# Where the block-index row is loaded into the statistics buffer during the prologue

A Trainium2 kernel in raw Bass, reviewed for correctness before it was run.

## The reference

~~~python
import numpy as np
import jax
import jax.numpy as jnp
def _softmax(x, axis=-1):
    return jax.nn.softmax(x, axis=axis)
def _gelu(x):
    return jax.nn.gelu(x, approximate=True)
def _silu(x):
    return jax.nn.silu(x)
def _sigmoid(x):
    return jax.nn.sigmoid(x)
def _layernorm(x, axis=-1, eps=1e-05):
    m = jnp.mean(x, axis=axis, keepdims=True)
    v = jnp.var(x, axis=axis, keepdims=True)
    return (x - m) / jnp.sqrt(v + eps)
def _scatter_add(tgt, idx, src, axis=0):
    return tgt.at[idx].add(src)
def _segment_sum(src, seg, n):
    return jax.ops.segment_sum(src, seg, n)
kernel_name = 'mk_gnn_preln_d2_gnn_r8_747c07'
def setup_inputs(seed: int=0):
    np.random.seed(seed)
    _w = jnp.asarray
    def _rec_inputs():
        import jax
        import jax.numpy as jnp
        _gk = jax.random.key(seed)
        x = -0.0005121 + 1.001 * jax.random.normal(jax.random.fold_in(_gk, 1), (12500, 64), jnp.float32)
        src = jax.random.randint(jax.random.fold_in(_gk, 2), (200000,), 0, 12500, jnp.int32)
        dst = jax.random.randint(jax.random.fold_in(_gk, 3), (200000,), 0, 12500, jnp.int32)
        _o = jnp.argsort(dst, stable=True)
        src = src[_o]
        dst = dst[_o]
        edge_attr_64 = 0.000102155 + 1.00015 * jax.random.normal(jax.random.fold_in(_gk, 11), (200000, 64), jnp.float32)
        return (x, src, dst, edge_attr_64)
    x, src, dst, edge_attr_64 = _rec_inputs()
    def _L0_gnn_setup():
        import jax, jax.numpy as jnp
        import numpy as np
        N, E, F, H, ED = (6250, 62500, 64, 4, 64)
        NEG_SLOPE = 0.2
        BN_EPS = 1e-05
        SM_EPS = 1e-16
        def gatv2_layer(x, edge_index, edge_attr, W_l, b_l, W_r, b_r, W_e, att, bias, gamma, beta):
            n = x.shape[0]
            x_l = (x @ W_l + b_l).reshape(n, H, F)
            x_r = (x @ W_r + b_r).reshape(n, H, F)
            src0, dst0 = (edge_index[0], edge_index[1])
            cnt = jax.ops.segment_sum(jnp.ones((edge_attr.shape[0],), x.dtype), dst0, num_segments=n)
            loop_attr = jax.ops.segment_sum(edge_attr, dst0, num_segments=n) / jnp.maximum(cnt, 1.0)[:, None]
            src = jnp.concatenate([src0, jnp.arange(n, dtype=src0.dtype)])
            dst = jnp.concatenate([dst0, jnp.arange(n, dtype=dst0.dtype)])
            ea = jnp.concatenate([edge_attr, loop_attr], axis=0)
            e_emb = (ea @ W_e).reshape(-1, H, F)
            m = jax.nn.leaky_relu(x_l[src] + x_r[dst] + e_emb, NEG_SLOPE)
            alpha = jnp.einsum('ehf,hf->eh', m, att)
            amax = jax.ops.segment_max(alpha, dst, num_segments=n)
            ex = jnp.exp(alpha - amax[dst])
            denom = jax.ops.segment_sum(ex, dst, num_segments=n)
            alpha = ex / (denom[dst] + SM_EPS)
            out = jax.ops.segment_sum(x_l[src] * alpha[..., None], dst, num_segments=n)
            out = out.mean(axis=1) + bias
            mu = out.mean(axis=0)
            var = out.var(axis=0)
            out = gamma * (out - mu) * jax.lax.rsqrt(var + BN_EPS) + beta
            return jax.nn.relu(out)
        key = jax.random.key(seed)
        ks = jax.random.split(key, 12)
        s = 1.0 / np.sqrt(F)
        se = 1.0 / np.sqrt(ED)
        return {'x': jax.random.normal(ks[0], (N, F), jnp.float32), 'edge_index': jax.random.randint(ks[1], (2, E), 0, N, jnp.int32), 'edge_attr': jax.random.normal(ks[2], (E, ED), jnp.float32), 'W_l': jax.random.normal(ks[3], (F, H * F), jnp.float32) * s, 'b_l': jnp.zeros((H * F,), jnp.float32), 'W_r': jax.random.normal(ks[4], (F, H * F), jnp.float32) * s, 'b_r': jnp.zeros((H * F,), jnp.float32), 'W_e': jax.random.normal(ks[5], (ED, H * F), jnp.float32) * se, 'att': jax.random.normal(ks[6], (H, F), jnp.float32) * s, 'bias': jnp.zeros((F,), jnp.float32), 'gamma': jnp.ones((F,), jnp.float32), 'beta': jnp.zeros((F,), jnp.float32)}
    _L0_gnn_all = _L0_gnn_setup()
    _L0_gnn_in = {k: v for k, v in _L0_gnn_all.items() if k in ('W_l', 'b_l', 'W_r', 'b_r', 'W_e', 'att', 'bias', 'gamma', 'beta')}
    del _L0_gnn_all
    def _L1_gnn_setup():
        import jax, jax.numpy as jnp
        import numpy as np
        N_NODES = 12500
        N_EDGES = 150000
        DIM_IN = 64
        DIM_OUT = 64
        key = jax.random.key(seed)
        k_x, k_e, k_wl, k_wr = jax.random.split(key, 4)
        x = jax.random.normal(k_x, (N_NODES, DIM_IN), dtype=jnp.float32)
        edge_index = jax.random.randint(k_e, (2, N_EDGES), 0, N_NODES, dtype=jnp.int64)
        scale = 1.0 / np.sqrt(DIM_IN)
        w_l = jax.random.uniform(k_wl, (DIM_OUT, DIM_IN), dtype=jnp.float32, minval=-scale, maxval=scale)
        w_r = jax.random.uniform(k_wr, (DIM_OUT, DIM_IN), dtype=jnp.float32, minval=-scale, maxval=scale)
        b = jnp.zeros((DIM_OUT,), dtype=jnp.float32)
        return {'x': x, 'edge_index': edge_index, 'w_l': w_l, 'w_r': w_r, 'b': b}
    _L1_gnn_all = _L1_gnn_setup()
    _L1_gnn_in = {k: v for k, v in _L1_gnn_all.items() if k in ('w_l', 'w_r', 'b')}
    del _L1_gnn_all
    return {'x': x, 'src': src, 'dst': dst, 'edge_attr_64': edge_attr_64, 'L0_gnn_W_l': _L0_gnn_in['W_l'], 'L0_gnn_b_l': _L0_gnn_in['b_l'], 'L0_gnn_W_r': _L0_gnn_in['W_r'], 'L0_gnn_b_r': _L0_gnn_in['b_r'], 'L0_gnn_W_e': _L0_gnn_in['W_e'], 'L0_gnn_att': _L0_gnn_in['att'], 'L0_gnn_bias': _L0_gnn_in['bias'], 'L0_gnn_gamma': _L0_gnn_in['gamma'], 'L0_gnn_beta': _L0_gnn_in['beta'], 'L1_gnn_w_l': _L1_gnn_in['w_l'], 'L1_gnn_w_r': _L1_gnn_in['w_r'], 'L1_gnn_b': _L1_gnn_in['b']}
def reference(x, src, dst, edge_attr_64, L0_gnn_W_l, L0_gnn_b_l, L0_gnn_W_r, L0_gnn_b_r, L0_gnn_W_e, L0_gnn_att, L0_gnn_bias, L0_gnn_gamma, L0_gnn_beta, L1_gnn_w_l, L1_gnn_w_r, L1_gnn_b):
    import jax
    import jax.numpy as jnp
    def _L0_gnn_ref(x, edge_index, edge_attr, W_l, b_l, W_r, b_r, W_e, att, bias, gamma, beta):
        import jax, jax.numpy as jnp
        import numpy as np
        N, E, F, H, ED = (6250, 62500, 64, 4, 64)
        NEG_SLOPE = 0.2
        BN_EPS = 1e-05
        SM_EPS = 1e-16
        def gatv2_layer(x, edge_index, edge_attr, W_l, b_l, W_r, b_r, W_e, att, bias, gamma, beta):
            n = x.shape[0]
            x_l = (x @ W_l + b_l).reshape(n, H, F)
            x_r = (x @ W_r + b_r).reshape(n, H, F)
            src0, dst0 = (edge_index[0], edge_index[1])
            cnt = jax.ops.segment_sum(jnp.ones((edge_attr.shape[0],), x.dtype), dst0, num_segments=n)
            loop_attr = jax.ops.segment_sum(edge_attr, dst0, num_segments=n) / jnp.maximum(cnt, 1.0)[:, None]
            src = jnp.concatenate([src0, jnp.arange(n, dtype=src0.dtype)])
            dst = jnp.concatenate([dst0, jnp.arange(n, dtype=dst0.dtype)])
            ea = jnp.concatenate([edge_attr, loop_attr], axis=0)
            e_emb = (ea @ W_e).reshape(-1, H, F)
            m = jax.nn.leaky_relu(x_l[src] + x_r[dst] + e_emb, NEG_SLOPE)
            alpha = jnp.einsum('ehf,hf->eh', m, att)
            amax = jax.ops.segment_max(alpha, dst, num_segments=n)
            ex = jnp.exp(alpha - amax[dst])
            denom = jax.ops.segment_sum(ex, dst, num_segments=n)
            alpha = ex / (denom[dst] + SM_EPS)
            out = jax.ops.segment_sum(x_l[src] * alpha[..., None], dst, num_segments=n)
            out = out.mean(axis=1) + bias
            mu = out.mean(axis=0)
            var = out.var(axis=0)
            out = gamma * (out - mu) * jax.lax.rsqrt(var + BN_EPS) + beta
            return jax.nn.relu(out)
        return gatv2_layer(x, edge_index, edge_attr, W_l, b_l, W_r, b_r, W_e, att, bias, gamma, beta)
    def _L1_gnn_ref(x, edge_index, w_l, w_r, b):
        import jax, jax.numpy as jnp
        import numpy as np
        N_NODES = 12500
        N_EDGES = 150000
        DIM_IN = 64
        DIM_OUT = 64
        src = edge_index[0]
        dst = edge_index[1]
        n = x.shape[0]
        msgs = x[src]
        summed = jax.ops.segment_sum(msgs, dst, num_segments=n)
        deg = jax.ops.segment_sum(jnp.ones((msgs.shape[0],), dtype=x.dtype), dst, num_segments=n)
        mean_aggr = summed / jnp.maximum(deg, 1.0)[:, None]
        out = mean_aggr @ w_l.T + x @ w_r.T + b
        return out
    edge_index = jnp.stack([src, dst])
    h = jnp.maximum(_layernorm(x, axis=-1), 0.0)
    x = x + _L0_gnn_ref(h, edge_index, edge_attr_64, L0_gnn_W_l, L0_gnn_b_l, L0_gnn_W_r, L0_gnn_b_r, L0_gnn_W_e, L0_gnn_att, L0_gnn_bias, L0_gnn_gamma, L0_gnn_beta)
    h = jnp.maximum(_layernorm(x, axis=-1), 0.0)
    x = x + _L1_gnn_ref(h, edge_index, L1_gnn_w_l, L1_gnn_w_r, L1_gnn_b)
    return x
_drawn_inputs = setup_inputs
def setup_inputs(seed=0):
    import zlib
    import numpy as np
    out = dict(_drawn_inputs(seed))
    spreads = {'L0_gnn_b_l': (0.0, 0.463),
     'L0_gnn_b_r': (0.0, 0.458),
     'L0_gnn_bias': (0.0, 0.8),
     'L0_gnn_gamma': (1.0, 0.2),
     'L0_gnn_beta': (0.0, 0.1),
     'L1_gnn_b': (0.0, 0.1)}
    factors = {}
    for name, (base, spread) in spreads.items():
        noise = np.random.default_rng([zlib.crc32(name.encode()), seed]).standard_normal(out[name].shape)
        drawn = base * np.exp(spread * noise) if base else spread * noise
        out[name] = jnp.asarray(drawn.astype(out[name].dtype))
    for name, factor in factors.items():
        out[name] = (out[name] * factor).astype(out[name].dtype)
    return out
~~~

## The kernel before

This version failed with a data race:

~~~text
RaceCondition: Single-core race (core 0)
WRITE(sm) without proper synchronization with prior op READ(sm) which is DVE instruction #31, but this WRITE is only synchronized with DVE instructions through #28. The current op is SDMA packets on HWDGE queue of SP (qSPDynamicHW) engines 0 (#17 on engine 0).
Prior Instruction I-233 : DVE TensorTensor wait:S[sv]>=30 out=[dt.float32@AL_set:[[6656, 128], [1, 3136]]] in=[dt.float32@BIG_set:[[32656, 128], [1, 3136]], dt.float32@sm_set+784:[[1666, 128], [1, 49], [0, 64]]] op=AluOpType.subtract  update:S[sv]++1
Current Instruction I-227 :  SP DMACopy wait:S[d8]>=48 out=[dt.int32@sm_set:[[1666, 1], [1, 1664]]] in=[dt.int32@tabD_set:[[1664, 1], [1, 1664]]] queue=qSPDynamicHW mode=Copy oob_is_err=True cce_op=AluOpType.bypass single_packet=False ant_dge_precooked=True  update:S[d8]+=16
~~~

Parts that the change does not touch are left out, as marked.

~~~python
import numpy as np
N, E, F, H = 12500, 200000, 64, 4
NB = 98
NP = NB * 128
NT = 1563
NS = 1664
G = 128
NIT = NS // G
NHALF = NS // 16
WC = 66
MC = H * WC
AC = 329
CH = NS * 128 // 32
BIGNEG = -1.0e30
def build(nc, x, src_t, dst_t, dfirst, ea, w_l, b_l, w_r, b_r, w_e, rep, bias, v_l, v_r, cst, trow, out):
    import concourse.bass as bass
    from concourse import mybir
    f32, bf16, i32 = mybir.dt.float32, mybir.dt.bfloat16, mybir.dt.int32
    ALU, ACT, AX = mybir.AluOpType, mybir.ActivationFunctionType, mybir.AxisListType
    ds = bass.ds
    V, A, P, Q, S = nc.vector, nc.scalar, nc.tensor, nc.gpsimd, nc.sync
    def sb(name, shape, dt=f32):
        return nc.alloc_sbuf_tensor(name, shape, dt).ap()
    def dram(name, shape, dt=f32):
        return nc.dram_tensor(name, shape, dt, kind="Internal").ap()
    BIG = sb("BIG", [128, 26000 + NS * 4])
    AL = sb("AL", [128, NS * 4])
    LM = BIG[:, 26000:26000 + NS * 4]
    X0, SCR = BIG[:, 0:NB * F], BIG[:, NB * F:2 * NB * F]
    def tab(k):
        return BIG[:, 2 * NB * F + 16 + k * NS:2 * NB * F + 16 + (k + 1) * NS]
    X = AL[:, 0:NB * F]
    C = sb("C", [128, 128 + 128 + 13 + 2 + 13])
    ident, iota, sidx, padm = C[:, 0:128], C[:, 128:256], C[:, 256:269], C[:, 269:270]
    pidx, below = C[:, 270:271], C[:, 271:284]
    ring2 = BIG[:, NB * MC:NB * MC + 4096].rearrange("p (s t f) -> p s t f", t=2, f=F)
    sT1 = BIG[:, NB * MC + 4096:NB * MC + 4096 + NS + 64].bitcast(i32)
    R = sb("R", [128, 16, AC])
    Rf = R.rearrange("p s c -> p (s c)")
    Wr = Rf[:, 0:2 * MC].rearrange("p (t c) -> p t c", c=MC)
    Wz = sb("Wz", [128, MC])
    Wzs = sb("Wzs", [128, MC])
    Wb = BIG[0:1, 32070:32070 + 2 * MC].rearrange("p (t c) -> p t c", c=MC)
    a8 = sb("a8", [128, MC])
    REP = sb("REP", [128, 256 + 192])
    Wl2 = sb("Wl2", [128, 2, F])
    allone = sb("allone", [128, 128])
    ones = allone[0:1, :]
    ZR = sb("ZR", [128, 4096])
    zall = ZR[:, 0:2048].rearrange("p (s t f) -> p s t f", t=2, f=F)
    zring = ZR.rearrange("p (s t f) -> p s t f", t=2, f=F)
    zo = Rf[:, 528:1040].rearrange("p (t c) -> p t c", c=256)
    tmp = sb("tmp", [128, MC])
    oh = ZR[:, 2048:4096].rearrange("p (q s n) -> p q s n", q=4, n=128)
    mS = sb("mS", [128, 4, 16], i32)
    mR = sb("mR", [128, 4, 16])
    alq = sb("alq", [128, 2, 64])
    lmS = sb("lmS", [128, 4, 64])
    sm = sb("sm", [128, 17, NB])
    bT = sm.rearrange("p k b -> p (k b)")[0:1, 0:NS].bitcast(i32)
    sc2 = sb("sc2", [128, 3])
    rc = sb("rc", [128, NB])
    rbf_ = Rf[:, 1040:1040 + 12 * AC]
    rb = rbf_.rearrange("p (s c) -> p s c", c=AC)
    rB = rbf_[:, 0:2048].bitcast(bf16).rearrange("p (h s e) -> p h s e", h=2, e=128)
    ohT = rbf_[:, 2048:3072].rearrange("p (q s n) -> p q s n", q=2, n=128)
    hw = rbf_[:, 0:2048].rearrange("p (g h f) -> p g h f", h=4, f=F)
    PS = nc.alloc_psum_tensor("PS", [128, 8, 512], f32).ap()
    hD = dram("hD", [NP, F])
    h2D = dram("h2D", [NP, F])
    keyD = dram("keyD", [1, NS * 128 + 2])
    relF = dram("relF", [128, NS + 32])
    relD = dram("relD", [NHALF + 1, 16 * 128], bf16)
    tabD = dram("tabD", [3, NS], i32)
    zD = dram("zD", [NS // 4, 128, 8 * F])
    lmD = dram("lmD", [128, (NHALF + 2) * 64])
    class Tick:
        def __init__(self, name):
            self.s, self.n = nc.alloc_semaphore(name), 0
        def on(self, ins, k=1):
            ins.then_inc(self.s, k)
            self.n += k
            return ins
        def wait(self, *engines):
            for e in engines:
                e.wait_ge(self.s, self.n)
    class Flow:
        def __init__(self, name):
            self.s, self.n, self.eng = nc.alloc_semaphore(name), 0, None
        def take(self, eng, k=1):
            assert self.eng in (None, eng)
            self.eng = eng
            self.n += k
            eng.wait_ge(self.s, self.n)
        def close(self):
            if self.n:
                self.eng.wait_ge(self.s, self.n).then_inc(self.s, -self.n)
            self.n, self.eng = 0, None
    def take1(eng, sem):
        eng.wait_ge(sem, 1).then_inc(sem, -1)
    def close(*flows):
        for f in flows:
            f.close()
    sv, sa, sp, sg = Tick("sv"), Tick("sa"), Tick("sp"), Tick("sg")
    nsem = [0]
    def dsem():
        nsem[0] += 1
        return Tick(f"d{nsem[0]}")
    def dma(eng, o, i, t):
        t.on(eng.dma_start(o, i), 16)
    def v(ins):
        sv.on(ins)
        sv.wait(V)
    def barrier():
        nc.all_engine_barrier()
    def bc(ap, shape):
        return ap.to_broadcast(shape)
    dW, dC, dX, dT = dsem(), dsem(), dsem(), dsem()
    X03, X3 = (t.rearrange("p (b f) -> p b f", f=F) for t in (X0, X))
    dF, TR = tab(0)[0:1, 0:NT].bitcast(i32), tab(1)[0:1, 0:NT]
    dma(A, dF, dfirst, dT)
    dma(S, TR, trow, dT)
    dma(A, C, cst, dC)
    dma(A, X03, x.rearrange("(b p) f -> p b f", p=128), dX)
    def by_head(t, rows):
        return t[rows, :].rearrange("p (h c) -> p h c", c=WC)
    Wz4 = by_head(Wz, slice(0, 128))
    Wr4 = Wr.rearrange("p t (h c) -> p t h c", c=WC)
    a84 = by_head(a8, slice(0, 128))
    Wb4 = Wb.rearrange("p t (h c) -> p t h c", c=WC)
    dma(S, REP, rep, dW)
    dma(S, Wz4[0:64, :, 0:F], w_l.rearrange("k (h f) -> k h f", f=F), dW)
    dma(S, Wz4[64:128, :, 0:F], w_e.rearrange("k (h f) -> k h f", f=F), dW)
    sg.on(Q.memset(Wr, 0.0))
    sg.wait(S)
    for t in range(2):
        dma(S, Wr4[64 * t:64 * t + 64, t, :, 0:F], w_r.rearrange("k (h f) -> k h f", f=F), dW)
    dma(S, Wb4[:, 0, :, 0:F], b_l.rearrange("(o h f) -> o h f", o=1, f=F), dW)
    dma(S, Wb4[:, 1, :, 0:F], b_r.rearrange("(o h f) -> o h f", o=1, f=F), dW)
    for h in range(H):
        dma(S, Wl2[(h % 2) * 64:(h % 2) * 64 + 64, h // 2, :], w_l[:, h * F:(h + 1) * F], dW)
    sg.on(Q.memset(allone, 1.0))
    ONE = tab(5)[:, 0:225]
    sg.on(Q.memset(ONE, 1.0))
    sg.on(Q.memset(a84[:, :, 64:65], 1.0))
    sg.on(Q.memset(a84[:, :, 65:66], -1.0))
    sg.on(Q.memset(sT1[:, NS:NS + 64], 0))
    pad = sc2[0:1, 2:3]
    sg.on(Q.memset(pad, -5.0))
    dK = dsem()
    sg.wait(S)
    dma(S, keyD[:, 0:1], pad, dK)
    dma(S, keyD[:, NS * 128 + 1:NS * 128 + 2], pad, dK)
    CMP = tab(4)[:, 0:225]
    dT.wait(V)
    dC.wait(V, P, A)
    prow, fbi = tab(3)[0:1, 0:NT], tab(2)[0:1, 0:NT].bitcast(i32)
    v(V.tensor_scalar(fbi, dF, 7, None, ALU.arith_shift_right))
    v(V.tensor_tensor(prow, fbi, TR, ALU.add))
    v(V.memset(prow[:, 0:1], 0.0))
    sv.wait(P)
    sg.wait(P)
    TB = PS[:, 0:4, :].rearrange("p k c -> p (k c)")
    for c in range(4):
        w = min(512, NT - 512 * c)
        sp.on(P.matmul(TB[:, 512 * c:512 * c + w], ones, prow[:, 512 * c:512 * c + w], start=True, stop=True))
    sp.wait(V)
    sg.wait(V)
    cnt, bst, b128, eoff, bcl = (sm[:, i, 0:13] for i in range(11, 16))
    for k in range(13):
        lo, hi = max(0, 128 * k - 97), min(NT, 128 * k + 128)
        sv.on(V.scalar_tensor_tensor(CMP[:, 0:hi - lo], TB[:, lo:hi], sidx[:, k:k + 1], ONE[:, 0:hi - lo],
                                     ALU.is_le, ALU.mult, accum_out=cnt[:, k:k + 1]))
        sv.wait(V)
    v(V.tensor_tensor(cnt, cnt, below, ALU.add))
    tI, tI3, slot = sb("tI", [128, 3, 13], i32), sb("tI3", [128, 13], i32), sm[:, 6, 0:13]
    v(V.tensor_copy(tI[:, 0, :], cnt))
    sv.wait(Q)
    dGs, dG, dB = dsem(), dsem(), dsem()
    sI = tab(6).bitcast(i32).rearrange("p (k e) -> p k e", e=128)
    dI = tab(7).bitcast(i32).rearrange("p (k e) -> p k e", e=128)
    for o, t, d in ((sI, src_t, dGs), (dI, dst_t, dG)):
        for k in range(13):
            d.on(Q.indirect_dma_start(o[:, k, :], None, t, bass.IndirectOffsetOnAxis(tI[:, 0, k:k + 1], 0)), 16)
    v(V.tensor_tensor(bst, sidx, cnt, ALU.subtract))
    v(V.tensor_scalar(b128, bst, 128.0, None, ALU.mult))
    v(V.tensor_scalar(bcl, bst, float(NB - 1), None, ALU.min))
    v(V.tensor_scalar(eoff, cnt, 128.0, None, ALU.mult))
    v(V.tensor_copy(tI[:, 1, :], bcl))
    v(V.tensor_copy(tI[:, 2, :], eoff))
    v(V.tensor_scalar(tI3, tI[:, 0, :], 127, None, ALU.bitwise_and))
    v(V.tensor_copy(slot, tI3))
    v(V.tensor_scalar(slot, slot, float(F), None, ALU.mult))
    v(V.tensor_copy(tI3, slot))
    sv.wait(S)
    with nc.allow_non_contiguous_dma(reason="three small tables, once"):
        for r, t in enumerate((tI[:, 1, :], tI[:, 2, :], tI3)):
            dma(S, tabD[r, :].rearrange("(k p) -> p k", p=128), t, dB)
    dB.wait(S)
    dma(S, bT, tabD[0:1, :], dB)
    halves = slice(0, NB // 2), slice(NB // 2, NB)
    def squared(to, frm):
        sv.wait(A)
        sa.on(A.activation(to, frm, ACT.Square))
        return sa.n
    def layernorm_relu(xin, hout, s3, t0, to, t):
        mean, var, rstd = sm[:, t0, :], sm[:, t0 + 1, :], sm[:, t0 + 2, :]
        to, full, there = to.rearrange("(b p) f -> p b f", p=128), [128, NB // 2, F], []
        for b in halves:
            v(V.tensor_reduce(mean[:, b], xin[:, b], AX.X, ALU.add))
            v(V.tensor_scalar(mean[:, b], mean[:, b], 1.0 / F, None, ALU.mult))
            v(V.tensor_tensor(hout[:, b], xin[:, b], bc(mean[:, b].unsqueeze(2), full), ALU.subtract))
            there.append(squared(s3[:, b], hout[:, b]))
        for k, b in enumerate(halves):
            V.wait_ge(sa.s, there[k])
            v(V.tensor_reduce(var[:, b], s3[:, b], AX.X, ALU.add))
            v(V.tensor_scalar(var[:, b], var[:, b], 1.0 / F, 1e-5, ALU.mult, ALU.add))
            sv.wait(A)
            sa.on(A.activation(var[:, b], var[:, b], ACT.Sqrt))
            there[k] = sa.n
        for k, b in enumerate(halves):
            V.wait_ge(sa.s, there[k])
            v(V.reciprocal(rstd[:, b], var[:, b]))
            v(V.scalar_tensor_tensor(hout[:, b], hout[:, b], 0.0, bc(rstd[:, b].unsqueeze(2), full), ALU.max, ALU.mult))
            sv.wait(S)
            dma(S, to[:, b], hout[:, b], t)
    dX.wait(V)
    H0 = AL[:, 0:NB * F]
    H03 = H0.rearrange("p (b f) -> p b f", f=F)
    dH = dsem()
    layernorm_relu(X03, H03, SCR.rearrange("p (b f) -> p b f", f=F), 8, hD, dH)
    SF = tab(5)
    dGs.wait(A)
    sv.wait(A)
    sa.on(A.copy(SF, tab(6).bitcast(i32)))
    sa.wait(P)
    for k in range(13):
        sp.on(P.transpose(PS[:, 4 + k // 4, (k % 4) * 128:(k % 4) * 128 + 128], SF[:, k * 128:k * 128 + 128], ident))
    sp.wait(A)
    sg.wait(A)
    for q in range(4):
        w = min(512, NS - 512 * q)
        sa.on(A.copy(sT1[:, 512 * q:512 * q + w], PS[:, 4 + q, 0:w]))
    sa.wait(A, P)
    i1_rdy = Flow("i1_rdy")
    for half in range(4):
        A.copy(mS[:, half, :], sT1[:, 16 * half:16 * half + 16]).then_inc(i1_rdy.s, 1)
    dW.wait(V, P)
    sg.wait(V)
    lin = sm[:, 5, 0:4]
    prod = tmp[:, 0:256].rearrange("p (h f) -> p h f", f=F)
    attv = REP[:, 0:256].rearrange("p (h f) -> p h f", f=F)
    def extend(w4, n):
        v(V.tensor_tensor(prod[n], w4[:, :, 0:F], attv[n], ALU.mult))
        v(V.tensor_reduce(lin[n], prod[n], AX.X, ALU.add))
        v(V.tensor_scalar(w4[:, :, 64], lin[n], 0.2, None, ALU.mult))
        v(V.tensor_scalar(w4[:, :, 65], lin[n], -0.2, None, ALU.mult))
    v(V.tensor_scalar(a84[:, :, 0:F], attv, 0.8, None, ALU.mult))
    v(V.tensor_tensor(Wb4[:, 0, :, 0:F], Wb4[:, 0, :, 0:F], Wb4[:, 1, :, 0:F], ALU.add))
    extend(Wz4, slice(0, 128))
    for t in range(2):
        extend(Wr4[64 * t:64 * t + 64, t], slice(64 * t, 64 * t + 64))
    extend(Wb4[:, 0, :, :], slice(0, 1))
    v(V.tensor_copy(Wzs, Wz))
    v(V.tensor_tensor(Wzs[0:64, :], Wzs[0:64, :], Wr[0:64, 0, :], ALU.add))
    v(V.tensor_scalar(Wl2, Wl2, 0.25, None, ALU.mult))
    sv.wait(P)
    sp.on(P.matmul(PS[:, 4, 0:MC], ones, Wb[:, 0, :], start=True, stop=True))
    sp.wait(V)
    v(V.tensor_copy(tmp, PS[:, 4, 0:MC]))
    dG.wait(V)
    DFf, RELf, V1, V2, MR = tab(1), tab(2), tab(3), tab(4), tab(6)
    RB = tab(0)[:, 0:NS // 2].bitcast(bf16)
    REL, DF = (t.rearrange("p (k e) -> p k e", e=128) for t in (RELf, DFf))
    v(V.tensor_copy(DFf, tab(7).bitcast(i32)))
    for k in range(13):
        sv.on(V.tensor_scalar(REL[:, k, :], DF[:, k, :], b128[:, k:k + 1], None, ALU.subtract))
    sv.wait(V, P)
    for k in range(13):
        sp.on(P.transpose(PS[:, k // 4, (k % 4) * 128:(k % 4) * 128 + 128], RELf[:, k * 128:k * 128 + 128], ident))
    v(V.tensor_copy(RB, RELf))
    sv.wait(S)
    dM = dsem()
    dma(S, relD[0:NHALF].rearrange("(k a) (b e) -> (a b) k e", a=8, e=128), RB.rearrange("p (k e) -> p k e", e=128), dM)
    dma(S, relD[NHALF:NHALF + 1].rearrange("a (b e) -> (a b) e", e=128), RB[0:16, 0:128], dM)
    rel_there = dM.n
    v(V.tensor_scalar(V1, RELf, 0.0, None, ALU.is_ge))
    v(V.scalar_tensor_tensor(V2, RELf, 127.0, V1, ALU.is_le, ALU.mult))
    v(V.scalar_tensor_tensor(V1, DFf, 1.0, V2, ALU.add, ALU.mult))
    v(V.tensor_scalar(V2, V1, -1.0, None, ALU.add))
    sv.wait(S)
    dma(S, keyD[:, 1:1 + NS * 128].rearrange("o (k p e) -> (o p) k e", p=128, e=128),
        V2.rearrange("p (k e) -> p k e", e=128), dK)
    sp.wait(V)
    sa.wait(V)
    for q in range(4):
        w = min(512, NS - 512 * q)
        sv.on(V.tensor_copy(MR[:, 512 * q:512 * q + w], PS[:, q, 0:w]))
    sv.wait(S, P)
    dma(S, relF[:, 0:NS], MR, dM)
    dma(S, relF[:, NS:NS + 32], MR[:, 0:32], dM)
    z4 = zo.rearrange("p t (u c) -> p (t u) c", c=128)
    at = {}
    for p in range(NB // 2 + 1):
        if p < NB // 2:
            if p >= 2:
                P.wait_ge(sa.s, at["copy", p - 2])
            sp.on(P.transpose(PS[:, p % 2, 0:128], H0[:, 128 * p:128 * p + 128], ident))
            if p >= 4:
                A.wait_ge(sp.s, at["mul", 2 * p - 7])
            sp.wait(A)
            sa.on(A.copy(z4[:, p % 4, :], PS[:, p % 2, 0:128]))
            at["copy", p] = sa.n
        if p >= 1:
            p -= 1
            P.wait_ge(sa.s, at["copy", p])
            for b in (2 * p, 2 * p + 1):
                if b >= 6:
                    P.wait_ge(sv.s, at["out", b - 6])
                if b == NB // 2 - 3:
                    dM.wait(V)
                    dK.wait(V)
                m = PS[:, 2 + b % 6, 0:MC]
                sp.on(P.matmul(m, z4[:, p % 4, :], Wr[:, b % 2, :], start=True, stop=True))
                at["mul", b] = sp.n
                sp.wait(V)
                sv.on(V.tensor_tensor(BIG[:, b * MC:(b + 1) * MC], m, tmp, ALU.add))
                at["out", b] = sv.n
    dB.wait(S, V, P)
    dH.wait(Q)
    def sems(name, n):
        return [nc.alloc_semaphore(f"{name}{i}") for i in range(n)]
    def flows(name, n):
        return [Flow(f"{name}{i}") for i in range(n)]
    hs = sems("hs", 16)
    assert [q.num for q in hs] == list(range(hs[0].num, hs[0].num + 16))
    es, st, mr, mb, mf = flows("es", 16), flows("st", 16), flows("mr", 4), flows("mb", 2), flows("mf", 2)
    gf, t_rdy, zo_rdy, oh_rdy, m_rdy, free1, wt_rdy, go, fin = flows("p1_", 9)
    for k in (0, 8):
        Q.inc_swdge_sem(hs[k:k + 8], [64] * 8, mode="add")
    for q in st:
        S.sem_inc(q.s, 16)
    S.sem_inc(mf[1].s, 1)
    S.sem_inc(free1.s, 3)
    def zslot(j):
        return zring[:, j, :, :] if j < 32 else ring2[:, j - 32, :, :]
    def zquad(q):
        return zring[:, 4 * q:4 * q + 4, :, :] if q < 8 else ring2[:, 4 * q - 32:4 * q - 28, :, :]
    def load_rel_turned(row, p):
        S.dma_start(rB[:, p, :, :].rearrange("p s e -> p (s e)"),
                    relD[row, :].rearrange("a c -> (a c)").partition_broadcast(128)).then_inc(mb[p].s, 16)
    TAKE1 = [2, 1, 0] + [1] * 29
    def scores_of(p):
        return PS[:, 2 + 2 * (p % 3):4 + 2 * (p % 3), 0:MC]
    class Table:
        made = {}
        def __init__(self, eng, tab, i, name, top, span=G, some=16):
            self.eng, self.tab, self.i, self.top, self.span, self.some = eng, tab, i, top, span, some
            if name not in self.made:
                self.made[name] = [eng.alloc_register(f"{name}{j}") for j in range(16)]
            self.regs = self.made[name]
        def __call__(self, j):
            if j % self.some == 0:
                r = j % 16
                self.eng.load(self.regs[r:r + self.some], self.tab[0:1, ds(self.i * self.span + j, self.some)])
            return self.eng.snap(self.regs[j % 16], min_val=0, max_val=self.top)
    def ahead(eng, ap):
        eng.lower_ap(ap)
        return ap
    def load_rel(row, slot):
        S.dma_start(mR[:, slot, :], relF[:, ds(row, 16)]).then_inc(mr[slot].s, 16)
    iota_ps = PS[:, 7, 384:512]
    def onehots(q):
        k = q % 4
        return V.tensor_tensor(oh[:, q % 4, :, :], bc(iota_ps.unsqueeze(1), [128, 4, 128]),
                               bc(mR[:, (q // 4) % 4, 4 * k:4 * k + 4].unsqueeze(2), [128, 4, 128]), ALU.is_equal)
    def onehots_turned(q):
        p = (q // 4) % 2
        if q % 4 == 0:
            mb[p].take(V, 16)
        k = q % 4
        return V.tensor_scalar(ohT[:, q % 2, :, :], rB[:, p, 4 * k:4 * k + 4, :], pidx, None, ALU.is_equal)
    S.wait_ge(dM.s, rel_there)
    load_rel_turned(ds(0, 1), 0)
    for q in range(2):
        onehots_turned(q).then_inc(oh_rdy.s, 1)
    close(mb[0])
    def load_edges():
        with S.Fori(0, NS // 64) as i:
            et = Table(S, tabD[1:2, :], i, "e", NT * 128 - 128, 64)
            for j in range(64):
                half = j // 16
                if j % 16 == 8:
                    mf[(half + 1) % 2].take(S)
                    load_rel_turned(ds(i * 4 + half + 1, 1), (half + 1) % 2)
                if j % 4 == 0:
                    st[j // 4].take(S, 16)
                    S.sem_inc(gf.s, 1)
                S.dma_start(zslot(j)[:, 1, :], ea[ds(et(j), 128), :]).then_inc(es[j // 4].s, 16)
            close(*st, *mf)
    def gather_sources():
        with Q.Fori(0, NS // 64):
            for j in range(64):
                q = j // 4
                if j % 16 == 0:
                    i1_rdy.take(Q)
                    Q.inc_swdge_sem(hs[q:q + 4], [64] * 4, mode="sub")
                    Q.sem_inc(go.s, 1)
                if j % 4 == 0:
                    gf.take(Q)
                Q.indirect_dma_start(zslot(j)[:, 0, :], None, hD,
                                     bass.IndirectOffsetOnAxis(mS[:, j // 16, j % 16:j % 16 + 1], 0)
                                     ).then_inc(hs[q], 16)
            close(i1_rdy, gf)
    def score_products():
        with P.Fori(0, NS // 64) as i:
            pt = Table(P, bT, i, "pb", NB - 1, 64)
            def turn(p):
                for j in (2 * p, 2 * p + 1):
                    if j % 16 == 0:
                        take1(P, go.s)
                    if j % 4 == 0:
                        P.wait_ge(hs[j // 4], 64)
                        es[j // 4].take(P, 64)
                    ins = P.transpose(PS[:, p % 2, (j % 2) * 128:(j % 2) * 128 + 128],
                                      zslot(j).rearrange("p t f -> p (t f)"), ident)
                ins.then_inc(t_rdy.s, 1)
            def products(p):
                if TAKE1[p]:
                    free1.take(P, TAKE1[p])
                zo_rdy.take(P)
                for j in (2 * p, 2 * p + 1):
                    xr = ahead(P, BIG[:, ds(pt(j) * MC, MC)])
                    if j % 4 == 0:
                        oh_rdy.take(P)
                    m = scores_of(p)[:, j % 2, :]
                    P.matmul(m, zo[:, p % 2, (j % 2) * 128:(j % 2) * 128 + 128], Wz, start=True, stop=False)
                    ins = P.matmul(m, ohT[:, (j // 4) % 2, j % 4, :], xr, start=False, stop=True)
                ins.then_inc(m_rdy.s, 1)
            turn(0)
            for p in range(32):
                if p + 1 < 32:
                    turn(p + 1)
                products(p)
            close(*es, oh_rdy, free1, zo_rdy)
    def keep_turned():
        with A.Fori(0, NS // 64) as i:
            for p in range(32):
                t_rdy.take(A)
                A.copy(zo[:, p % 2, :], PS[:, p % 2, 0:256]).then_inc(zo_rdy.s, 1)
                if p % 8 == 7:
                    A.copy(mS[:, p // 8, :], sT1[:, ds(i * 64 + 64 + 2 * p - 14, 16)]).then_inc(i1_rdy.s, 1)
                if p % 2 == 1:
                    q = p // 2
                    A.dma_start(zD[ds(i * 16 + q, 1), :, :].rearrange("a p c -> (a p) c"),
                                zquad(q).rearrange("p s t f -> p (s t f)")).then_inc(st[q].s, 16)
            close(t_rdy)
    def scores():
        def weighted(p):
            m = scores_of(p)
            return V.scalar_tensor_tensor(m, m, 0.0, bc(a8.unsqueeze(1), [128, 2, MC]), ALU.max, ALU.mult)
        def summed(p):
            return V.tensor_reduce(alq[:, (p // 8) % 2, 8 * (p % 8):8 * (p % 8) + 8].rearrange("p (s h) -> p s h", h=H),
                                   scores_of(p).rearrange("p s (h c) -> p s h c", c=WC), AX.X, ALU.add)
        with V.Fori(0, NS // 64) as i:
            for p in range(32):
                m_rdy.take(V)
                weighted(p).then_inc(wt_rdy.s, 1)
                if p % 2 == 1:
                    onehots_turned(p // 2 + 2).then_inc(oh_rdy.s, 1)
                if p % 8 == 6:
                    V.sem_inc(mf[(p // 8) % 2].s, 1)
                if p % 8 == 5 and p > 8:
                    V.tensor_copy(AL[:, ds(i * 256 + 64 * (p // 8 - 1), 64)], alq[:, (p // 8 - 1) % 2, :])
                if p > 0:
                    wt_rdy.take(V)
                    summed(p - 1).then_inc(free1.s, 1)
            wt_rdy.take(V)
            summed(31).then_inc(free1.s, 1)
            V.drain().then_inc(fin.s, 1)
            fin.take(V)
            V.tensor_copy(AL[:, ds(i * 256 + 192, 64)], alq[:, 1, :])
            close(*mb, m_rdy, wt_rdy, fin)
    dM.wait(S)
    dK.wait(S)
    load_edges()
    gather_sources()
    score_products()
    keep_turned()
    scores()
    barrier()
    for q in st:
        S.wait_ge(q.s, 16)
    stored = nc.alloc_semaphore("stored")
    S.sem_inc(stored, 1)
    D, dD = BIG[:, 25998:25998 + CH + 2], dsem()
    kf = keyD[0, :]
    for h in range(4):
        dma(S, D[h:128:4, :], bass.AP(kf.tensor, 0, [[CH, 32], [1, CH + 2]]), dD)
    Fl, AT = BIG[:, 6660:6660 + CH + 1], BIG[:, 13320:13320 + CH]
    AL4 = AL.rearrange("p (j c h) -> p c j h", c=52, h=4)
    CP = BIG[:, 0:CH]
# ... lines 503 to 525 left out
    B = D[:, 0:CH]
# ... lines 527 to 556 left out
    FWD = AL
# ... lines 558 to 676 left out
    def adds2():
        with V.Fori(0, NS // L2) as i:
            vt = Table(V, bT, i, "wb", NB - 1, L2, 4)
            for j in range(L2):
                a, s = ahead(V, BIG[:, ds(vt(j) * AC, AC)]), j + 12
# ... lines 682 to 701 left out
    ACC = BIG[:, 0:NB * AC].rearrange("p (b c) -> p b c", c=AC)
    es3 = ACC[:, :, 265:329]
    den, Mx, ct = ACC[:, :, 256:260], ACC[:, :, 260:264], ACC[:, :, 264]
    SM = sm
# ... lines 706 to 714 left out
    GB = 7
    NG = NB // GB
# ... lines 717 to 879 left out
    bT3 = rbf_[0:1, NS:2 * NS].bitcast(i32)
    dma(S, bT3, tabD[0:1, :], dB)
    dma(S, X3, x.rearrange("(b p) f -> p b f", p=128), dX)
    sg.on(Q.memset(AG, 0.0))
# ... lines 884 to 934 left out
    layernorm_relu(X3, H23, SQ3, 8, h2D, dH2)
    dB.wait(V)
    sg.wait(V)
    dH2.wait(Q)
# ... lines 939 to 999 left out
    def sums3():
        with P.Fori(0, NS // 64) as i:
            pt = Table(P, tabD[2:3, :], i, "sl", (G - 1) * F, 64)
            for j in range(64):
                rows = ahead(P, BIG[:, ds(pt(j), F)])
# ... lines 1005 to 1071 left out
def kernel(**inputs):
# ... lines 1073 to 1078 left out
    arrays = {
# ... lines 1080 to 1086 left out
        "rep": np.tile(np.concatenate([a["L0_gnn_att"].reshape(-1), a["L0_gnn_gamma"], a["L0_gnn_beta"],
# ... lines 1088 to 1092 left out
    arrays["cst"] = np.concatenate([np.eye(128), np.tile(p[None, :], (128, 1)), p[:, None] + 128 * np.arange(13)[None, :],
                                    (p < N - (NB - 1) * 128)[:, None], p[:, None],
                                    np.tile(np.maximum(0, 128 * np.arange(13) - 97)[None, :] - 1, (128, 1))], axis=1).astype(np.float32)
# ... lines 1096 to 1098 left out
    aps = [nc.dram_tensor(k, t.shape, mybir.dt.from_np(t.dtype), kind="ExternalInput").ap() for k, t in arrays.items()]
    out = nc.dram_tensor("out", (NP, F), mybir.dt.float32, kind="ExternalOutput").ap()
# ... lines 1101 to 1104 left out
~~~

## The change

The row `bT`, which tells each 128-edge tile which block of nodes it belongs to, shares its bytes with the statistics buffer `sm` to save SBUF. The change issues its load from `tabD` later in the prologue, once the layer norm, the weight extension and the relative-index work have finished with `sm`. The score and accumulation loops then read the row through register loads, as before.

~~~diff
--- before.py
+++ after.py
@@ -196,9 +196,8 @@
     with nc.allow_non_contiguous_dma(reason="three small tables, once"):
         for r, t in enumerate((tI[:, 1, :], tI[:, 2, :], tI3)):
             dma(S, tabD[r, :].rearrange("(k p) -> p k", p=128), t, dB)
     dB.wait(S)
-    dma(S, bT, tabD[0:1, :], dB)
     halves = slice(0, NB // 2), slice(NB // 2, NB)
     def squared(to, frm):
         sv.wait(A)
         sa.on(A.activation(to, frm, ACT.Square))
@@ -296,8 +295,9 @@
     for q in range(4):
         w = min(512, NS - 512 * q)
         sv.on(V.tensor_copy(MR[:, 512 * q:512 * q + w], PS[:, q, 0:w]))
     sv.wait(S, P)
+    dma(S, bT, tabD[0:1, :], dB)
     dma(S, relF[:, 0:NS], MR, dM)
     dma(S, relF[:, NS:NS + 32], MR[:, 0:32], dM)
     z4 = zo.rearrange("p t (u c) -> p (t u) c", c=128)
     at = {}
~~~

## The check

The check is the build for the chip, then a run in the instruction-level simulator with its race detector on. The run must end, and the outputs must be finite and agree with the reference within bounds. The ways it can end:

A. it passes
B. a data race: two accesses to the same memory (SBUF, PSUM or DRAM) that nothing orders, a PSUM bank conflict among them
C. a semaphore race: a wait that different increments can meet, or an increment or clear that is not ordered with a wait and can change what the wait sees
D. deadlock or hang: instructions wait on each other for ever, whether the build finds the cycle, the simulator stops, or the run times out
E. NaN or inf turns up in an output or on the way
F. wrong values: finite, but they differ from the reference by more than the check allows
G. a read of memory that was never written or still holds another tile's data, or an access out of bounds
H. the build refuses the kernel: no space, an operand or instruction that the hardware rules do not allow, or a check of the builder such as low-precision accumulation
I. the chip stops the program with an error

## The review, before the run

**Overlap of `bT` and `sm`.** `bT` is partition 0 of `sm`, words 0 to 1663 of 17·98 = 1666, so it covers every row used as scratch. The visible prologue users are these:
- `cnt, bst, b128, eoff, bcl` in rows 11 to 15, and `slot` in row 6.
- `mean, var, rstd` in rows 8 to 10, words 784 to 1077.
- `lin` in row 5, words 490 to 493.

In the old place the load raced with all of the later ones, and `lin` or the layer norm could also have overwritten the loaded indices.

**VectorE against the new load.** The last reader of `sm` is the `REL` loop, which takes `b128[:, k:k + 1]` as a scalar. It precedes the `MR` copies. Every Vector instruction up to there ticks `sv`, through `v(...)` or `sv.on(...)`. The new load follows `sv.wait(S, P)`, which covers the last `MR` copy, so SP has waited for all of them.

**ScalarE against the new load.** Its only access to `sm` is the in-place `Sqrt` on `var[:, b]`. VectorE waits with `V.wait_ge(sa.s, there[k])` before the reciprocal, and the reciprocal ticks `sv`. The order therefore reaches SP transitively. `Square` writes `SCR`, not `sm`. No GpSimd or TensorE instruction in the visible prologue touches `sm`; `pad` is in `sc2`.

**Source of the load.** The three `tabD` stores raise `dB` to 48, and `dB.wait(S)` still stands directly after them. SP's later load cannot read `tabD` early.

**Readers of `bT`.** The load brings `dB` to 64. `dB.wait(S, V, P)` comes after the node-table loop, so it asks for 64, the sum of all four transfers. A partial set of completions cannot meet it. TensorE (`pb`) and VectorE (`wb`) both wait there before any register load. The largest `pb` index is 25·64 + 63 = 1663, inside the row.

**Life of `bT` after the load.** The node-table loop writes `BIG`, `zo` and PSUM only. The score loops write `alq`, `AL`, `ohT`, `mS` and the rings. `SM = sm` appears only after `adds2`, and the later phase reloads the indices into `bT3` in `rbf_`. The second layer norm reuses rows 8 to 10 when `bT` is dead. The middle phase is not all shown, so a use of `sm` there cannot be excluded.

**Deadlock.** SP waits only for past Vector ticks. VectorE next needs SP through `dM.wait(V)` and `dK.wait(V)` at b = 46, and those transfers follow without a wait on VectorE's later work. No cycle is formed.

**`BIG` against the tables.** The tables start at word 12560. The first node block reaching them is b = 47, words 12408 to 12671. The waits at b = 46 cover the DMA reads of `RB`, `V2` and `MR`. This is unchanged.

**Turned one-hots.** Each of `mf[0]` and `mf[1]` gets two increments and two takes per trip, with one seeded in `mf[1]`. Each of `mb[0]` and `mb[1]` gets 32 per trip and gives back 32. The last row read is 25·4 + 4 = 104, and `relD` has 105 rows.

**Place of least trust.** `S.wait_ge(dM.s, rel_there)` asks for 32 while four transfers, 64 in total, may be in flight on `dM`. The Trainium skill page "DMA: Bandwidth & Descriptors" says that two in-flight transfers sharing a semaphore can fill each other's counts. Taken strictly, the first `relD` read is ordered only if completions on the SP queue count in order. All four transfers span 16 or 128 partitions on one queue, so per-engine order is regular. The wait predates this change, but the earlier run stopped before reaching it.

**Build and numerics.** No shape, dtype or allocation changes, and the earlier version got as far as simulation. The arithmetic is untouched apart from the index row now being intact.

Chances: A 73%, B 10%, C 5%, D 2%, E 1%, F 6%, G 2%, H 1%, I 0%.

Forecast: A.

## The result

The version failed with a semaphore race.

~~~text
SemaphoreRace: SP (I-1109) waits for semaphore $114 d10 >= 32, which can be met by SP (I-385) (incremented it to 16), SP (I-386) (incremented it to 32) and also by SP (I-406) (incremented it to 48), SP (I-407) (incremented it to 64): on hardware the wait may pass after either.
~~~

## The repair

A later version passed the same check. Against the failing version:

~~~diff
--- before.py
+++ after.py
@@ -273,22 +273,21 @@
     REL, DF = (t.rearrange("p (k e) -> p k e", e=128) for t in (RELf, DFf))
     v(V.tensor_copy(DFf, tab(7).bitcast(i32)))
     for k in range(13):
         sv.on(V.tensor_scalar(REL[:, k, :], DF[:, k, :], b128[:, k:k + 1], None, ALU.subtract))
     sv.wait(V, P)
     for k in range(13):
         sp.on(P.transpose(PS[:, k // 4, (k % 4) * 128:(k % 4) * 128 + 128], RELf[:, k * 128:k * 128 + 128], ident))
     v(V.tensor_copy(RB, RELf))
     sv.wait(S)
-    dM = dsem()
-    dma(S, relD[0:NHALF].rearrange("(k a) (b e) -> (a b) k e", a=8, e=128), RB.rearrange("p (k e) -> p k e", e=128), dM)
-    dma(S, relD[NHALF:NHALF + 1].rearrange("a (b e) -> (a b) e", e=128), RB[0:16, 0:128], dM)
-    rel_there = dM.n
+    dM, dRD = dsem(), dsem()
+    dma(S, relD[0:NHALF].rearrange("(k a) (b e) -> (a b) k e", a=8, e=128), RB.rearrange("p (k e) -> p k e", e=128), dRD)
+    dma(S, relD[NHALF:NHALF + 1].rearrange("a (b e) -> (a b) e", e=128), RB[0:16, 0:128], dRD)
     v(V.tensor_scalar(V1, RELf, 0.0, None, ALU.is_ge))
     v(V.scalar_tensor_tensor(V2, RELf, 127.0, V1, ALU.is_le, ALU.mult))
     v(V.scalar_tensor_tensor(V1, DFf, 1.0, V2, ALU.add, ALU.mult))
     v(V.tensor_scalar(V2, V1, -1.0, None, ALU.add))
     sv.wait(S)
     dma(S, keyD[:, 1:1 + NS * 128].rearrange("o (k p e) -> (o p) k e", p=128, e=128),
         V2.rearrange("p (k e) -> p k e", e=128), dK)
     sp.wait(V)
     sa.wait(V)
@@ -314,18 +313,19 @@
         if p >= 1:
             p -= 1
             P.wait_ge(sa.s, at["copy", p])
             for b in (2 * p, 2 * p + 1):
                 if b >= 6:
                     P.wait_ge(sv.s, at["out", b - 6])
                 if b == NB // 2 - 3:
                     dM.wait(V)
                     dK.wait(V)
+                    dRD.wait(V)
                 m = PS[:, 2 + b % 6, 0:MC]
                 sp.on(P.matmul(m, z4[:, p % 4, :], Wr[:, b % 2, :], start=True, stop=True))
                 at["mul", b] = sp.n
                 sp.wait(V)
                 sv.on(V.tensor_tensor(BIG[:, b * MC:(b + 1) * MC], m, tmp, ALU.add))
                 at["out", b] = sv.n
     dB.wait(S, V, P)
     dH.wait(Q)
     def sems(name, n):
@@ -374,19 +374,19 @@
         k = q % 4
         return V.tensor_tensor(oh[:, q % 4, :, :], bc(iota_ps.unsqueeze(1), [128, 4, 128]),
                                bc(mR[:, (q // 4) % 4, 4 * k:4 * k + 4].unsqueeze(2), [128, 4, 128]), ALU.is_equal)
     def onehots_turned(q):
         p = (q // 4) % 2
         if q % 4 == 0:
             mb[p].take(V, 16)
         k = q % 4
         return V.tensor_scalar(ohT[:, q % 2, :, :], rB[:, p, 4 * k:4 * k + 4, :], pidx, None, ALU.is_equal)
-    S.wait_ge(dM.s, rel_there)
+    dRD.wait(S)
     load_rel_turned(ds(0, 1), 0)
     for q in range(2):
         onehots_turned(q).then_inc(oh_rdy.s, 1)
     close(mb[0])
     def load_edges():
         with S.Fori(0, NS // 64) as i:
             et = Table(S, tabD[1:2, :], i, "e", NT * 128 - 128, 64)
             for j in range(64):
                 half = j // 16
~~~

## Which parts matter

Each of these was run through the same check:

- the repair without its part at lines 323 to 323 (from `m = PS[:, 2 + b % 6, 0:MC]`) of the failing version: passed the check

## Why

**The semaphore.** `dsem()` numbers its semaphores in call order: `dW, dC, dX, dT` are d1 to d4, `dK` is d5, `dGs, dG, dB` are d6 to d8, `dH` is d9 and `dM` is d10. The earlier race message agrees, since its load on `dB` shows `S[d8]`. So `d10` is `dM`.

**Increments and wait, in code order, all on SP.**
- Two stores to `relD` use `dM`. They bring it to 16 and 32 (I-385, I-386). `rel_there = dM.n` records 32.
- Two stores to `relF` use the same `dM`. They bring it to 48 and 64 (I-406, I-407).
- `S.wait_ge(dM.s, rel_there)` then asks for 32 (I-1109). It guards `load_rel_turned(ds(0, 1), 0)`, which reads row 0 of `relD`.

The value 32 was the total when it was recorded, but not when it was waited for. SP issues the two `relF` stores before the wait and nothing on SP waits for `dM` between them. `dM.wait(V)` in the node-table loop holds VectorE, not SP.

**The arithmetic.** A transfer that uses all 16 DMA engines adds its 16 as one increment per engine, and the engines finish independently. If each of the four transfers uses 16 engines, eight engines that have finished all four give 8 · 4 = 32. The other eight may still have `relD` bytes to write. The wait passes although the first two stores are incomplete. This is the alternative the tool states: 32 "can be met by" the first pair "and also by" the second.

`dB.wait(S, V, P)` does not close the gap. It proves the `bT` load complete, and the earlier message shows that load as "engines 0". If it uses that engine alone, its completion says nothing about the other engines' `relD` writes.

**What repairs it.** The `relD` stores move to their own semaphore `dRD`, and the wait becomes `dRD.wait(S)`. Only two transfers ever raise `dRD`, and their sum is 32, so 32 now means that both have landed. This is a cure: the read of `relD` now waits for exactly the stores that fill it.

**What the check did not need.** The added `dRD.wait(V)` in the node-table loop is not part of the cure, since the repair without it passed. It restores a cover that `dM.wait(V)` used to give directly. VectorE soon overwrites `BIG` where `RB` lies, and the `relD` stores read `RB`.

Why the check passes without that line is not printed. A likely reason is that `dM.wait(V)` and `dK.wait(V)` demand full counts of later SP stores that cover 128 partitions, hence the same 16 engines.

**What has nothing to do with it.** The moved `bT` load raises `dB`, not `dM`. The `dM` stores and the wait stand unchanged from the version before, which stopped at the `sm` race. The move stays in the version that passes, so it is a sound answer to that earlier race.

**Not settled.** Replacing the wait by `dM.wait(S)`, which asks for all 64, should also remove the ambiguity (not run). It would hold SP for the `relF` stores as well. No run shows stale `relD` bytes being read. The two essential pieces of the repair were not run apart from each other.

## On a chip

It could do harm on a chip if the `bT` load, which SP awaits first through `dB`, does not run on every engine that writes `relD`: SP could read row 0 of `relD` before it is fully written, and the first one-hots would then be wrong with no error. The Trainium skill page "DMA: Bandwidth & Descriptors" reports stale data on trn2 when two in-flight transfers share a semaphore. Here the Vector work between the two pairs of stores makes the window narrow, and no run shows it being hit.

## The review in hindsight

The review named the cause and chose another letter. It quoted `S.wait_ge(dM.s, rel_there)`, gave 32 against 64, cited the rule on shared semaphores, and still gave C only 5%.

The step that went wrong is "All four transfers span 16 or 128 partitions on one queue, so per-engine order is regular." Order within each engine says nothing about order between engines. Counting would have shown it: eight engines with four increments each reach 32 while the other eight have reported nothing. The shared queue was taken as an ordering without being checked against that sum.

The next sentence, "The wait predates this change, but the earlier run stopped before reaching it", should have raised the risk. A wait that no run has reached is untested, and the change removed the failure that had hidden it.

The review had already used the right test on `dB`: the wait asks for "the sum of all four transfers", so a partial set cannot meet it. The same test on `dM` fails, because 32 is half of the 64 already issued.

Its account of the moved load agrees with the result: the reported race is not on `sm`, and the move stays in the version that passes.

## What to carry to other kernels

For every wait on a DMA semaphore, compare the value with the sum of all increments that any engine may have issued by the time of the wait, not with the value recorded earlier. If the sum is larger, later transfers may meet the wait, and sharing one queue does not prevent it. Give a group of transfers its own semaphore and wait for its full count, as the passing version did. When a change clears an early failure, examine the unchanged waits after it as if they were new, because the earlier run may never have judged them.
